# A change to a kernel

A Trainium2 kernel in raw Bass. Each change is traced through the code before it is run; then its result is given, and at the end why.

## The inputs

From the reference program:

~~~python
kernel_name = 'mk_flamingo_gated_d2_seqx_r4_f7f04f'
~~~

The reference program's inputs, by name, type and shape:

~~~text
x: float32 [1, 2048, 256]
ctx_1024: float32 [1, 1601, 256]
mask_BxS2_bf1: bool [1, 1601]
g_xattn: float32 [2]
g_ffn: float32 [2]
L0_xattn_gm: float32 [256]
L0_xattn_bm: float32 [256]
L0_xattn_gl: float32 [256]
L0_xattn_bl: float32 [256]
L0_xattn_Wq: float32 [256, 1024]
L0_xattn_Wk: float32 [256, 1024]
L0_xattn_Wv: float32 [256, 1024]
L0_xattn_Wo: float32 [1024, 256]
L0_ffn_W1: float32 [1024, 256]
L0_ffn_b1: float32 [1024]
L0_ffn_W2: float32 [256, 1024]
L0_ffn_b2: float32 [256]
L0_ffn_scale: float32 []
L1_xattn_Wq: float32 [256, 256]
L1_xattn_bq: float32 [256]
L1_xattn_Wk: float32 [256, 256]
L1_xattn_bk: float32 [256]
L1_xattn_Wv: float32 [256, 256]
L1_xattn_bv: float32 [256]
L1_xattn_Wo: float32 [256, 256]
L1_xattn_bo: float32 [256]
L1_ffn_wqkv: float32 [2, 256, 1536]
L1_ffn_q_scale: float32 [2, 64]
L1_ffn_k_scale: float32 [2, 64]
L1_ffn_wo: float32 [2, 512, 256]
L1_ffn_ln_g: float32 [2, 256]
L1_ffn_ln_b: float32 [2, 256]
L1_ffn_w1: float32 [2, 256, 1364]
L1_ffn_b1: float32 [2, 1364]
L1_ffn_w2: float32 [2, 682, 256]
L1_ffn_b2: float32 [2, 256]
~~~

## The kernel

This version passes the check below. Parts that the changes do not touch are left out, as marked.

~~~python
import numpy as np
import concourse.bass as bass
from concourse import mybir
from contextlib import ExitStack
fp32 = mybir.dt.float32
fp16 = mybir.dt.float16
bf16 = mybir.dt.bfloat16
int32 = mybir.dt.int32
ALU = mybir.AluOpType
ACT = mybir.ActivationFunctionType
AX = mybir.AxisListType
P = 128
S, D = 2048, 256
# ... lines 14 to 28 left out
LEAD = 2
ds = bass.ds
FF_SCALE = 32.0
def scaled_hi(engine, hi, x):
    return engine.tensor_scalar(hi, x, FF_SCALE, None, ALU.mult)
def scaled_lo(engine, lo, x, hi):
    return engine.scalar_tensor_tensor(out=lo, in0=x, scalar=FF_SCALE, in1=hi, op0=ALU.mult, op1=ALU.subtract)
def take_hi(engine, hi, x):
    return engine.tensor_copy(hi, x)
def take_lo(engine, lo, x, hi):
    return engine.tensor_tensor(lo, x, hi, ALU.subtract)
# ... lines 40 to 44 left out
def chunk_loop(engine, chunks, lead, body):
    lead(0, 0)
    with engine.Fori(0, chunks // 2 - 1) as cc:
# ... lines 48 to 51 left out
class Memory:
    def __init__(self, nc, ctx):
        self.nc, self.ctx, self.sems, self.free = nc, ctx, {}, []
        self.X = self.sbuf("X", [P, ST, D])
        self.ident = self.sbuf("ident", [P, P])
        self.gate = self.sbuf("gate", [P, 4])
        self.mean = self.sbuf("mean", [P, ST])
        self.rstd = self.sbuf("rstd", [P, ST])
        self.spare = self.sbuf("spare", [P, 2, 1024])
        self.PS = ctx.enter_context(nc.psum_tensor("PS", [P, 8, BANK], fp32))
    def sbuf(self, name, shape, dtype=fp32):
        return self.ctx.enter_context(self.nc.sbuf_tensor(name, shape, dtype))
    def sem(self, name):
        self.sems[name] = self.free.pop() if self.free else self.ctx.enter_context(self.nc.semaphore(name))
        return self.sems[name]
    def give_back(self, prefix, sp):
        ended = [self.sems.pop(name) for name in list(self.sems) if name.startswith(prefix)]
        for sem in ended:
# ... lines 70 to 74 left out
        sb = lambda n, s, d=fp32: own.enter_context(nc.sbuf_tensor(f"{name}_{n}", s, d))
# ... lines 76 to 165 left out
def score_maxima_dve(nc, m, dve, spans, partial, negated, at, row, scored, reduced, base_s, base_r):
    with dve.Fori(0, ST) as t:
        for s, (c0, n) in enumerate(spans):
# ... lines 169 to 182 left out
class LoraStart:
    PAIRED, GROUPS = 8, 3
    def __init__(self, nc, m, w1_d, scale_d, ident_d):
# ... lines 186 to 191 stand in the diff
            m.sem(f"b_{n}") for n in ("w1_in", "small_in", "pairs_in", "scaled"))
        self.scale_ready, self.first_done, self.first_hi, self.first_split = (
            m.sem(f"b_{n}") for n in ("scale_ready", "first", "first_hi", "first_split"))
        self.SMALL_IN, self.PAIRS_IN = (self.GROUPS + 1) * 16, 2 * self.GROUPS * 16
    def load_small(self, sp):
        n = self.PAIRED
        sp.dma_start(self.scale[:], self.scale_d.partition_broadcast(P)).then_inc(self.small_in, 16)
        for g in range(self.GROUPS):
# ... lines 200 to 213 stand in the diff
        kv_hi, kv_lo = sb("kv_hi", [P, DK, KEYS], fp16), sb("kv_lo", [P, DK, KEYS], fp16)
        aff = sb("aff", [P, 4, DK])
        valid, valid_w = sb("valid", [P, KT]), sb("valid_w", [P, KT])
        aux_k, aux_q = sb("aux_k", [P, KEYS], fp16), sb("aux_q", [P, S], fp16)
        gate_raw = sb("gate_raw", [P, 4])
        mask_in, valid_in = sb("mask", [P, CTX], mybir.dt.uint8), sb("valid_in", [P, CT], mybir.dt.uint8)
        K_hi, K_lo = ([sb(f"K_{part}{e}", [P, KEYS], fp16) for e in range(2)] for part in ("hi", "lo"))
        Q_hi, Q_lo = ([sb(f"Q_{part}{e}", [P, S], fp16) for e in range(2)] for part in ("hi", "lo"))
# ... lines 222 to 226 left out
        w_hi, w_lo = ([sb(f"w{n}_{part}", [P, DK, P], fp16) for n in "qkv"] for part in ("hi", "lo"))
        W_SCALE = 64.0
        wo = sb("wo", [P, D])
        wo_hi, wo_lo = sb("wo_hi", [P, D], fp16), sb("wo_lo", [P, D], fp16)
        heads_hi, heads_lo = sb("heads_hi", [P, S], fp16), sb("heads_lo", [P, S], fp16)
# ... lines 232 to 235 left out
        squares = [[sb(f"squares{j}{i}", [P, BANK], bf16) for i in range(4)] for j in range(2)]
        head_ones = sb("head_ones", [P, 32], bf16)
        peaks, top, bound = sb("peaks", [P, 3]), sb("top", [1, 3]), sb("bound", [1, 1])
# ... lines 239 to 245 stand in the diff
        means = [(sb("ctx_mean", [P, CT]), sb("ctx_rstd", [P, CT])), (m.mean, m.rstd)]
        ctx_tile = lambda t: probs[t // 4][:, t % 4 * D:(t % 4 + 1) * D]
# ... lines 248 to 280 left out
        w_hi_done, w_split = m.sem("a_w_hi"), m.sem("a_w_split")
# ... lines 282 to 314 left out
        def pairs(engine, pair):
            for i in range(PAIRS):
                pair(i, i % 2, i == 0, i == PAIRS - 1)
        with nc.Block() as block:
            @block.sync
            def _(sp):
                def load_w(i):
                    if i:
                        sp.wait_ge(w_split, i * 3)
# ... lines 324 to 346 left out
                lora.load_small(sp)
                for i in range(PAIRS - 1):
                    load_w(i + 1)
# ... lines 350 to 356 stand in the diff
                nc.gpsimd.memset(ones[:], 1.0)
                nc.gpsimd.memset(head_ones[:], 0.0).then_inc(ones_done, 1)
                pool.wait_ge(ones_done, 1)
                for h in range(2):
                    nc.gpsimd.memset(head_ones[64 * h:64 * h + 64, h:h + 1], 1.0).then_inc(ones_done, 1)
                def split_wo(i):
# ... lines 363 to 369 left out
                    take_lo(nc.gpsimd, wo_lo[:], wo[:], wo_hi[:]).then_inc(wo_split, 1)
                def split_heads(i, c):
# ... lines 372 to 375 left out
                    take_lo(nc.gpsimd, heads_lo[:, cols], heads_outT[:, cols], heads_hi[:, cols]).then_inc(heads_split, 1)
# ... lines 377 to 382 left out
            def _(pe):
                def project(i, u, bank):
                    if u == 0:
                        pe.wait_ge(w_split, (i + 1) * 3)
                    products = [(w_lo, kv_hi), (w_hi, kv_lo), (w_hi, kv_hi)]
                    if u < NORMS:
                        c0, n = kcols[u] if u < NKU else (LAT0 + (u - NKU) * BANK, BANK)
                        for j, (w, kv) in enumerate(products):
# ... lines 391 to 393 left out
                    else:
                        t0 = (u - NORMS) * 4
                        for t in range(t0, min(t0 + 4, KT)):
                            for j, (w, kv) in enumerate(products):
# ... lines 398 to 421 left out
                def score(i, n, e, guarded):
# ... lines 423 to 429 left out
                    for j, (k, q) in enumerate(products):
# ... lines 431 to 468 left out
                def maxima(i, e):
                    pe.wait_ge(max_cleared, i + 1)
                    for h in range(2):
                        rows = slice(64 * h, 64 * h + 64)
                        base = (i * 2 + h) * MAX_REDUCED
                        for t in range(ST):
                            queries = slice(t * P, (t + 1) * P)
                            for s, (c0, n) in enumerate(spans):
                                pe.wait_ge(max_reduced, base + (t * len(spans) + s))
                                for b in range(-(-n // BANK)):
                                    k0, w = c0 + b * BANK, min(BANK, n - b * BANK)
                                    for j, (q, k) in enumerate(((Q_hi[e], K_hi[e]), (Q_hi[e], K_lo[e]),
# ... lines 481 to 545 left out
                def turn_group(G):
                    pe.wait_ge(ln_staged, G + 1)
                    if G >= 2:
                        pe.wait_ge(ln_moved, G - 1)
                    for k in range(DK):
                        for j in range(len(GROUPS[G][1])):
                            last = nc.tensor.transpose(m.PS[:, LN_BANK + 2 * (G % 2) + k, j * P:(j + 1) * P],
                                                       staged[G % 2][:, j * D + k * P:j * D + (k + 1) * P], m.ident[:])
                    last.then_inc(ln_turned, 1)
# ... lines 555 to 568 left out
                turn_group(0)
                turn_group(1)
                first_units([0])
                turn_group(2)
                first_units([1])
                turn_group(3)
                first_units([2, 12])
                turn_group(4)
                first_units([13])
                turn_group(5)
                first_units([14, 3])
                turn_group(6)
                first_units([4])
                turn_group(7)
# ... lines 583 to 593 left out
                pairs(pe, pair)
                total(PAIRS - 1, CHUNKS - 1)
                for u, bank in enumerate(LAST_MIX_BANKS):
# ... lines 597 to 602 left out
            def _(act):
                def move_group(G):
                    act.wait_ge(ln_turned, G + 1)
                    if G >= 2:
                        act.wait_ge(ln_split, G - 1)
                    kind, tiles, c0 = GROUPS[G]
                    n = len(tiles) * P
                    for k in range(DK):
                        for out in (turned_kv(G, k)[:, 0:n], kv_hi[:, k, c0:c0 + n]):
                            last = nc.scalar.activation(out, m.PS[:, LN_BANK + 2 * (G % 2) + k, 0:n], ACT.Identity,
                                                        scale=aff[:, 2 * kind, k:k + 1], bias=aff[:, 2 * kind + 1, k:k + 1])
                    last.then_inc(ln_moved, 1)
# ... lines 615 to 670 left out
                move_group(0)
                move_group(1)
# ... lines 673 to 675 left out
                move_group(2)
                take_first([1])
                move_group(3)
                take_first([2])
                move_group(4)
                move_group(5)
                take_first([3])
                move_group(6)
                take_first([4])
                move_group(7)
# ... lines 686 to 689 left out
                pairs(act, pair)
# ... lines 691 to 693 left out
                    nc.scalar.activation(heads_hi[:, cols], heads_outT[:, cols], ACT.Copy).then_inc(last_hi, 1)
                nc.scalar.preload_act_table(ACT.Sqrt)
                act.wait_ge(lora.w1_in, 16)
# ... lines 697 to 702 stand in the diff
                def chain(ins):
                    steps[0] += 1
                    ins.then_inc(ln_step, 1)
# ... lines 706 to 739 left out
                def stage(G):
                    if G >= 2:
                        dve.wait_ge(ln_turned, G - 1)
                    kind, tiles, _ = GROUPS[G]
                    mean, rstd = means[kind]
                    for j, t in enumerate(tiles):
                        x = m.X[:, t, :] if kind else ctx_tile(t)
                        last = nc.vector.tensor_scalar(staged[G % 2][:, j * D:(j + 1) * D], x, mean[:, t:t + 1], rstd[:, t:t + 1],
                                                       ALU.subtract, ALU.mult)
                    last.then_inc(ln_staged, 1)
# ... lines 750 to 760 left out
                def split_weight(i, j):
# ... lines 762 to 764 left out
                    if j % 2 == 0:
                        nc.vector.tensor_scalar(w_hi[w][:], wqkv[w][:], W_SCALE, None, ALU.mult).then_inc(w_hi_done, 1)
                        return
                    dve.wait_ge(w_hi_done, i * 3 + w + 1)
                    nc.vector.scalar_tensor_tensor(out=w_lo[w][:], in0=wqkv[w][:], scalar=W_SCALE, in1=w_hi[w][:],
                                                   op0=ALU.mult, op1=ALU.subtract).then_inc(w_split, 1)
# ... lines 771 to 815 left out
                def invert(i, c, j):
                    if j < PARTS:
                        dve.wait_ge(totalled, i * CHUNKS + (c + 1))
                        part = slice(j * P, (j + 1) * P)
                        nc.vector.reciprocal(inverse[:, part], m.PS[:, TOTAL, part]).then_inc(inverted, 1)
# ... lines 821 to 839 left out
                def scale_half(j):
                    part = slice(j * 2 * P, (j + 1) * 2 * P)
# ... lines 842 to 845 left out
                    nc.vector.tensor_tensor(heads, heads, inverse[:, part], ALU.mult).then_inc(heads_done, 1)
                    dve.wait_ge(last_hi, j + 1)
                    take_lo(nc.vector, heads_lo[:, cols], heads, heads_hi[:, cols]).then_inc(last_split, 1)
# ... lines 849 to 915 left out
                stage(0)
                stage(1)
# ... lines 918 to 922 left out
                stage(2)
# ... lines 924 to 929 left out
                stage(3)
                invert_second()
                stage(4)
# ... lines 933 to 939 left out
                stage(5)
                take_first([2, 12])
                split_group(4)
                stage(6)
# ... lines 944 to 946 left out
                stage(7)
# ... lines 948 to 965 left out
                dve.wait_ge(lora.small_in, lora.SMALL_IN)
                nc.vector.tensor_scalar(lora.scale[:], lora.scale[:], FF_SCALE, None, ALU.mult).then_inc(lora.scale_ready, 1)
                dve.wait_ge(bounded, 1)
                pairs(dve, pair)
# ... lines 970 to 990 left out
                def norm_first():
                    dve.wait_ge(root_done, 4)
                    chain(nc.vector.reciprocal(m.rstd[:, 0:4], head_work[:, 7, :]))
                    nc.vector.tensor_scalar(first[:], m.X[:, 0, :], m.mean[:, 0:1], m.rstd[:, 0:1],
                                            ALU.subtract, ALU.mult).then_inc(lora.first_done, 1)
                    dve.wait_ge(lora.first_done, 1)
                    take_hi(nc.vector, first_parts[:, 0, :], first[:]).then_inc(lora.first_hi, 1)
                    dve.wait_ge(lora.first_hi, 1)
                    take_lo(nc.vector, first_parts[:, 1, :], first[:], first_parts[:, 0, :]).then_inc(lora.first_split, 1)
                for u, bank in enumerate(LAST_MIX_BANKS):
# ... lines 1001 to 1007 stand in the diff
def lora_ffn(nc, m, lora, b1_d, w2_d, b2_d, prefetch):
    CH = S // BANK
    ROWS = lora.GROUPS * lora.PAIRED
    UPDATES = (0, 2, 1, 3, 4, 5, 6, 7)
    with ExitStack() as own:
        sb = lambda n, s, d=fp32: own.enter_context(nc.sbuf_tensor(f"b_{n}", s, d))
        W1T, W2T = lora.W1T, sb("W2T", [P, HT, D])
        b1, b2, scale, pairs = sb("b1", [P, HT]), sb("b2", [P, 2, D]), lora.scale, lora.pairs
# ... lines 1016 to 1019 left out
        blocks1, blocks2 = sb("blocks1", [ROWS, 4, D], fp16), sb("blocks2", [ROWS, 4, 4, D // 4], fp16)
        hidden = [sb(f"hidden{i}", [P, BANK]) for i in range(4)]
        hidden_hi, hidden_lo = ([sb(f"hidden_{part}{i}", [P, HT, BANK], fp16) for i in range(2)] for part in ("hi", "lo"))
        W1_hi, W2_hi, yT_hi = sb("W1_hi", [P, DK, H], fp16), sb("W2_hi", [P, HT, D], fp16), sb("yT_hi", [P, DK, S], fp16)
        W1_lo, W2_lo, yT_lo = sb("W1_lo", [P, DK, H], fp16), sb("W2_lo", [P, HT, D], fp16), sb("yT_lo", [P, DK, S], fp16)
        out_b = [sb(f"out{i}", [P, BANK]) for i in range(2)]
        w2_in, loaded, scaled = m.sem("b_w2_in"), m.sem("b_loaded"), lora.scaled
        stats_done, ln_step, root_wanted, root_done = (m.sem(f"b_{n}") for n in ("stats", "ln_step", "root_wanted", "root_done"))
        staged_done, turned, moved = (m.sem(f"b_{n}") for n in ("staged", "turned", "moved"))
        blocked, outer, updated = (m.sem(f"b_{n}") for n in ("blocked", "outer", "updated"))
        up, acted, down, biased, added = (m.sem(f"b_{n}") for n in ("up", "acted", "down", "biased", "added"))
        w_hi, w_split, y_hi, y_split, hid_hi, hidden_split = (
            m.sem(f"b_{n}") for n in ("w_hi", "w_split", "y_hi", "y_split", "hid_hi", "hidden_split"))
        LN_BANKS, DOWN = (4, 6, 6, 6), 4
        with nc.Block() as block:
            @block.sync
            def _(sp):
                sp.dma_start(W2T[:], w2_d).then_inc(w2_in, 16)
# ... lines 1038 to 1041 left out
            @block.gpsimd
            def _(pool):
                for t in range(HT):
# ... lines 1045 to 1052 stand in the diff
                    pe.wait_ge(staged_done, g + 1)
                    if g == 2:
                        pe.wait_ge(updated, 8)
                    if g == 3:
                        pe.wait_ge(moved, 3)
                    for k in range(DK):
                        for j in range(4):
                            last = nc.tensor.transpose(m.PS[:, LN_BANKS[g] + k, j * P:(j + 1) * P],
                                                       staged[g % 2][:, j, k * P:(k + 1) * P], m.ident[:])
                    last.then_inc(turned, 1)
                def outer1():
                    pe.wait_ge(blocked, 1)
                    for u in UPDATES[0:4]:
                        k, i = u // 2, 2 * (u % 2)
                        nc.tensor.matmul(m.PS[:, u, :], pairs[:, 1, k * P:(k + 1) * P],
                                         blocks1[:, i:i + 2, :].rearrange("p i d -> p (i d)"), start=True, stop=True).then_inc(outer, 1)
                def outer2():
                    pe.wait_ge(blocked, 5)
                    pe.wait_ge(moved, 2)
                    for r in range(4):
                        for half in range(2):
                            last = nc.tensor.matmul(m.PS[:, 4 + r, half * D:(half + 1) * D], pairs[:, 1, half * P:(half + 1) * P],
                                                    blocks2[:, r].rearrange("p i a -> p (i a)"), start=True, stop=True)
                        last.then_inc(outer, 1)
                def raise_tiles(c, tiles):
                    pe.wait_ge(y_split, c + 1)
                    for t in tiles:
                        pe.wait_ge(w_split, t + 1)
                        if c == 0 and t < 4:
                            pe.wait_ge(updated, UPDATES.index(t) + 1)
                        if c * HT + t >= 4:
                            pe.wait_ge(acted, c * HT + (t - 3))
                        for k in range(DK):
                            cols, tokens = slice(t * P, (t + 1) * P), slice(c * BANK, (c + 1) * BANK)
                            last = split_matmul(nc, m.PS[:, t % 4, :], (W1_hi[:, k, cols], W1_lo[:, k, cols]),
                                                (yT_hi[:, k, tokens], yT_lo[:, k, tokens]), k == 0, k == DK - 1)
                        last.then_inc(up, 1)
                def lower(c):
                    pe.wait_ge(w_split, HT + 1)
                    for u in range(2):
                        pe.wait_ge(hidden_split, (c + 1) * HT)
                        if c:
                            pe.wait_ge(biased, c * 2)
                        for t in range(2):
                            tokens = slice((2 * u + t) * P, (2 * u + t + 1) * P)
                            for h in range(HT):
                                last = split_matmul(nc, m.PS[:, DOWN + u, t * D:(t + 1) * D],
# ... lines 1100 to 1119 stand in the diff
                    act.wait_ge(turned, g + 1)
                    if g >= 2:
                        act.wait_ge(y_split, g - 1)
                    for k in range(DK):
                        last = nc.scalar.activation(yT[g % 2][:, k, :], m.PS[:, LN_BANKS[g] + k, :], ACT.Copy)
                    last.then_inc(moved, 1)
                def take_w1_hi(j):
# ... lines 1127 to 1129 left out
                    nc.scalar.activation(W1_hi[:, k, cols], W1T[:, k, cols], ACT.Copy).then_inc(w_hi, 1)
                def gelus(c, tiles):
                    for t in tiles:
                        n = c * HT + t
                        act.wait_ge(up, n + 1)
                        if n >= 4:
# ... lines 1136 to 1144 stand in the diff
                nc.scalar.activation(W2T[:], W2T[:], ACT.Copy, scale=FF_SCALE).then_inc(scaled, 1)
                act.wait_ge(root_wanted, 1)
                nc.scalar.activation(work[:, 7, :], work[:, 6, :], ACT.Sqrt).then_inc(root_done, 1)
                nc.scalar.preload_act_table(ACT.Gelu)
                act.wait_ge(loaded, 32)
                gelus(0, range(LEAD))
                move_group(1)
                gelus(0, range(LEAD, HT // 2))
                act.wait_ge(updated, 8)
                nc.scalar.activation(W2_hi[:], W2T[:], ACT.Copy).then_inc(w_hi, 1)
# ... lines 1155 to 1162 stand in the diff
            def _(dve):
                steps = [0]
                def chain(ins):
# ... lines 1166 to 1186 left out
                def stage(g):
                    if g >= 2:
                        dve.wait_ge(turned, g - 1)
                    for j in range(4):
                        t = g * 4 + j
                        last = nc.vector.tensor_scalar(staged[g % 2][:, j, :], m.X[:, t, :], m.mean[:, t:t + 1],
                                                       m.rstd[:, t:t + 1], ALU.subtract, ALU.mult)
                    last.then_inc(staged_done, 1)
                def place_blocks1():
                    dve.wait_ge(lora.pairs_in, lora.PAIRS_IN)
                    nc.vector.tensor_tensor(blocks1[:], pairs[:, 0:1, :].to_broadcast([ROWS, 4, D]),
                                            lora.mask[:, 0:4].unsqueeze(2).to_broadcast([ROWS, 4, D]),
                                            ALU.mult).then_inc(blocked, 1)
                def place_blocks2():
                    for r in range(4):
                        nc.vector.tensor_tensor(
                            blocks2[:, r], pairs[:, 0:1, :].rearrange("p o (a r) -> p o r a", r=4)[:, :, r, :].to_broadcast([ROWS, 4, D // 4]),
                            lora.mask[:, 4:8].unsqueeze(2).to_broadcast([ROWS, 4, D // 4]), ALU.mult).then_inc(blocked, 1)
                def update(places):
                    for j in places:
                        u = UPDATES[j]
                        dve.wait_ge(outer, j + 1)
                        w = (W1T[:, u // 2, (u % 2) * BANK:(u % 2 + 1) * BANK] if u < 4 else
                             W2T[:, 2 * (u - 4):2 * (u - 4) + 2, :].rearrange("p t o -> p (t o)"))
                        nc.vector.scalar_tensor_tensor(out=w, in0=m.PS[:, u, :], scalar=scale[:], in1=w,
                                                       op0=ALU.mult, op1=ALU.add).then_inc(updated, 1)
                def split_tokens(c):
                    tokens = slice(c * BANK, (c + 1) * BANK)
                    dve.wait_ge(moved, c + 1)
                    take_hi(nc.vector, yT_hi[:, :, tokens], yT[c % 2][:]).then_inc(y_hi, 1)
                    dve.wait_ge(y_hi, c + 1)
                    take_lo(nc.vector, yT_lo[:, :, tokens], yT[c % 2][:], yT_hi[:, :, tokens]).then_inc(y_split, 1)
                def split_tiles(c, tiles):
                    for t in tiles:
                        n = c * HT + t
# ... lines 1222 to 1226 left out
                        take_lo(nc.vector, hidden_lo[c % 2][:, t, :], hidden[t % 4][:],
                                hidden_hi[c % 2][:, t, :]).then_inc(hidden_split, 1)
                def output(c):
# ... lines 1230 to 1235 left out
                                                       op1=ALU.add).then_inc(biased, 1)
                    for u in range(2):
                        dve.wait_ge(biased, c * 2 + (u + 1))
# ... lines 1239 to 1246 stand in the diff
                split_tokens(0)
                update(range(2, 4))
                statistics()
                place_blocks2()
                invert_root()
                stage(1)
                split_tiles(0, range(LEAD))
                dve.wait_ge(scaled, 2)
# ... lines 1255 to 1270 stand in the diff
CH_HEADS, CH_D = 16, 16
GROUP = 4
LH, LD = 8, 64
INNER = LH * LD
class ProjectionWeights:
    SIGNALS = ("w_in", "qkv_scaled", "qkv_hi", "qkv_split")
    PIECES = [(k, slice(c * BANK, (c + 1) * BANK)) for c in range(3) for k in range(DK)]
    def __init__(self, nc, m, sources):
        self.nc, self.sources = nc, sources
        self.hi, self.lo = m.sbuf("qkv_hi", [P, DK, 3 * INNER], fp16), m.sbuf("qkv_lo", [P, DK, 3 * INNER], fp16)
# ... lines 1281 to 1283 left out
    def split(self, pool, raw, l):
# ... lines 1285 to 1289 left out
        for i, (k, cols) in enumerate(self.PIECES):
            pool.wait_ge(s["qkv_scaled"], l * n + i + 1)
            take_hi(nc.gpsimd, self.hi[:, k, cols], raw[:, k, cols]).then_inc(s["qkv_hi"], 1)
        for i, (k, cols) in enumerate(self.PIECES):
            pool.wait_ge(s["qkv_hi"], l * n + i + 1)
            take_lo(nc.gpsimd, self.lo[:, k, cols], raw[:, k, cols], self.hi[:, k, cols]).then_inc(s["qkv_split"], 1)
def add_projected(nc, m, name, src, w, bias, gate):
    with ExitStack() as own:
        sb = lambda n, s, d=fp32: own.enter_context(nc.sbuf_tensor(f"{name}_{n}", s, d))
# ... lines 1299 to 1373 left out
class ContextInputs:
    def __init__(self, nc, m, own, sources):
        sb = lambda n, s: own.enter_context(nc.sbuf_tensor(f"c_{n}", s, fp32))
# ... lines 1377 to 1381 left out
    def load(self, sp):
        ctxT_d, wq_d, wk_d, wv_d, bqk_d, bv_d = self.sources
        sp.dma_start(self.cT[:].rearrange("p (k n) -> p k n", k=DK), ctxT_d).then_inc(self.loaded, 16)
        for i, w_d in enumerate((wq_d, wk_d, wv_d)):
# ... lines 1386 to 1388 left out
def narrow_attention(nc, m, ci, rows_d, wo_d, bo_d, q_parts, k_parts, pw):
    SCALE = CH_D ** -0.5
    with ExitStack() as own:
        sb = lambda n, s, d=fp32: own.enter_context(nc.sbuf_tensor(f"c_{n}", s, d))
# ... lines 1393 to 1395 left out
        with ExitStack() as inner:
# ... lines 1397 to 1399 left out
            Kop = [si(f"Kop{i}", [P, CTX], fp16) for i in range(2)]
            Qop = [si(f"Qop{i}", [P, S], fp16) for i in range(2)]
            MAX_ROWS, OPERANDS = (32, 96), 12 * 16
            rows_in, ops_in = m.sem("c_rows_in"), [m.sem(f"c_ops_in{i}") for i in range(2)]
            def load_k(sp, h):
                row = 16 * (h % 8)
                for r, part in ((0, 0), (16, 1), (48, 0)):
                    for half in range(2):
                        sp.dma_start(Kop[h % 2][64 * half + r:64 * half + r + 16, :],
                                     k_parts[part][row:row + 16, h // 8, :]).then_inc(ops_in[h % 2], 16)
            def load_q(sp, h):
                row = 16 * (h % 8)
                for r, part in ((0, 0), (16, 0), (48, 1)):
                    for half in range(2):
                        sp.dma_start(Qop[h % 2][64 * half + r:64 * half + r + 16, :],
                                     q_parts[part][row:row + 16, h // 8, :]).then_inc(ops_in[h % 2], 16)
            with ExitStack() as proj:
                sp_ = lambda n, s, d=fp32: proj.enter_context(nc.sbuf_tensor(f"c_{n}", s, d))
                cT, w, bqk, bv = ci.cT[:].rearrange("p (k n) -> p k n", k=DK), ci.w, ci.bqk, ci.bv
                hi = [sp_("qh", [P, 2, S], fp16), sp_("kh", [P, 2, CTX], fp16)]
                lo = [sp_("ql", [P, 2, S], fp16), sp_("kl", [P, 2, CTX], fp16)]
# ... lines 1421 to 1440 left out
                with nc.Block() as block:
                    @block.sync
                    def _(sp):
# ... lines 1444 to 1449 left out
                        for qk, n_done in ((1, NK), (0, NU)):
                            sp.wait_ge(low_done, n_done)
                            parts, kept = (k_parts, kept_k) if qk else (q_parts, kept_q)
                            sp.dma_start(parts[0], hi[qk][:]).then_inc(kept, 16)
                            sp.dma_start(parts[1], lo[qk][:]).then_inc(kept, 16)
# ... lines 1455 to 1470 left out
                    def _(pe):
# ... lines 1472 to 1484 left out
                        def turn_group(g):
                            pe.wait_ge(staged_done, g + 1)
                            if g >= 2:
                                pe.wait_ge(x_moved, g - 1)
                            for k in range(DK):
                                for j in range(4):
                                    last = nc.tensor.transpose(m.PS[:, TURN_BANK + 2 * (g % 2) + k, j * P:(j + 1) * P],
                                                               staged[g % 2][:, j, k * P:(k + 1) * P], m.ident[:])
                            last.then_inc(x_turned, 1)
# ... lines 1494 to 1521 left out
                        turn_group(0)
                        project(range(NK - 2, NK))
                        turn_group(1)
                        for g in range(4):
                            project(range(NK + 2 * g, NK + 2 * g + 2))
                            if g + 2 < 4:
                                turn_group(g + 2)
# ... lines 1529 to 1538 left out
                    def _(act):
# ... lines 1540 to 1550 left out
                        def move_group(g):
                            act.wait_ge(x_turned, g + 1)
                            for k in range(DK):
                                last = nc.scalar.activation(xT[:, k, g * BANK:(g + 1) * BANK],
                                                            m.PS[:, TURN_BANK + 2 * (g % 2) + k, :], ACT.Copy)
                            last.then_inc(x_moved, 1)
# ... lines 1557 to 1563 left out
                        move_group(0)
                        take(range(NK - 2, NK))
                        move_group(1)
                        for g in range(4):
                            take(range(NK + 2 * g, NK + 2 * g + 2))
                            if g + 2 < 4:
                                move_group(g + 2)
                    @block.vector
                    def _(dve):
# ... lines 1573 to 1600 left out
                        def stage(g):
                            if g >= 2:
                                dve.wait_ge(x_turned, g - 1)
                            for j in range(4):
                                t = g * 4 + j
                                last = nc.vector.tensor_scalar(staged[g % 2][:, j, :], m.X[:, t, :], m.mean[:, t:t + 1],
                                                               m.rstd[:, t:t + 1], ALU.subtract, ALU.mult)
                            last.then_inc(staged_done, 1)
# ... lines 1609 to 1612 left out
                        stage(0)
                        low(range(3, NK - 2))
                        stage(1)
                        low(range(NK - 2, NK))
                        nc.vector.tensor_scalar(bqk[:, 0, :], bqk[:, 0, :], SCALE, None, ALU.mult).then_inc(bq_scaled, 1)
                        stage(2)
                        dve.wait_ge(bq_scaled, 1)
                        low(range(NK, NK + 2))
                        stage(3)
# ... lines 1622 to 1831 left out
class LayerWeights:
    def __init__(self, sb):
        self.tables, self.scales = sb("tables", [P, 2, ST, 2, LD]), sb("scales", [P, 2, 2, LD])
        self.masks, self.wo = sb("masks", [P, 2, 2 * P]), sb("wo", [P, 4, D])
        self.w1_hi, self.w1_lo = sb("w1_hi", [P, DK, 2, GT, P], fp16), sb("w1_lo", [P, DK, 2, GT, P], fp16)
        self.w2_hi, self.w2_lo = sb("w2_hi", [P, GT, D], fp16), sb("w2_lo", [P, GT, D], fp16)
# ... lines 1838 to 1844 left out
def load_ffn(sp, wm, w, l, s):
    for dst, src in ((wm.b1, w["b1"]), (wm.b2, w["b2"].partition_broadcast(P)), (wm.aff, w["aff"])):
        sp.dma_start(dst[:], src).then_inc(s["ffn_in"], 16)
    for part in range(W1_PARTS + W2_PARTS):
        if part >= RAW:
            sp.wait_ge(s["w_split"], l * (W1_PARTS + W2_PARTS) + part - RAW + 1)
        raw = wm.raw[part % RAW]
        if part < W1_PARTS:
            dst, src = raw[:].rearrange("p (k a n) -> p k a n", k=DK, a=2), w["w1"][:, :, :, part, :]
        else:
            t = 2 * (part - W1_PARTS)
            dst, src = raw[:].rearrange("p (t n) -> p t n", t=2), w["w2"][:, t:t + 2, :]
        sp.dma_start(dst, src).then_inc(s[f"raw{part % RAW}_in"], 16)
def windowed_attention(nc, m, name, Z, tn, pw, wm, w, l, s):
    base = l * ST
    with ExitStack() as own:
        sb = lambda n, sh, d=fp32: own.enter_context(nc.sbuf_tensor(f"{name}_{n}", sh, d))
# ... lines 1862 to 1864 left out
        zw_hi, zw_lo = ([sb(f"zw_{part}{i}", [P, DK, P], fp16) for i in range(Z_RING)] for part in ("hi", "lo"))
# ... lines 1866 to 1882 left out
        def after(engine, sem, count):
            if count > 0:
                engine.wait_ge(s[sem], count)
        with nc.Block() as block:
# ... lines 1887 to 1890 left out
            def _(pe):
                def score(w):
# ... lines 1893 to 1901 left out
                    for c in range(4):
                        for e in range(2):
# ... lines 1904 to 1909 left out
                            else:
                                for j, sl in enumerate((last_slot, slot)):
# ... lines 1912 to 2130 left out
            def _(dve):
# ... lines 2132 to 2198 left out
                def split_weights(part):
                    n = l * (W1_PARTS + W2_PARTS) + part + 1
                    dve.wait_ge(s[f"raw{part % RAW}_in"], 16 * (l * ((W1_PARTS + W2_PARTS) // RAW) + part // RAW + 1))
                    if part < W1_PARTS:
                        raw = wm.raw[part % RAW][:].rearrange("p (k a n) -> p k a n", k=DK, a=2)
                        hi, lo = wm.w1_hi[:, :, :, part, :], wm.w1_lo[:, :, :, part, :]
                    else:
                        t = 2 * (part - W1_PARTS)
                        raw = wm.raw[part % RAW][:].rearrange("p (t n) -> p t n", t=2)
                        hi, lo = wm.w2_hi[:, t:t + 2, :], wm.w2_lo[:, t:t + 2, :]
                    scaled_hi(nc.vector, hi, raw).then_inc(s["w_hi"], 1)
                    dve.wait_ge(s["w_hi"], n)
                    scaled_lo(nc.vector, lo, raw, hi).then_inc(s["w_split"], 1)
# ... lines 2212 to 2221 left out
                for w in range(ST + 1):
# ... lines 2223 to 2252 left out
                    if w == ST - 1:
                        tn.stage(dve, l, 0)
# ... lines 2255 to 2259 left out
            def _(pool):
# ... lines 2261 to 2273 left out
                def split_input(w):
# ... lines 2275 to 2280 left out
                    take_lo(nc.gpsimd, lo[:], x, hi[:]).then_inc(s["in_split"], 1)
# ... lines 2282 to 2327 left out
FFN_SIGNALS = LN_PARTS + ("up", "acted", "gated", "hid_hi", "hidden_split", "down", "biased", "f_added", "ffn_in", "raw0_in",
                          "raw1_in", "raw2_in", "w_hi", "w_split", "b1_scaled")
CH = S // BANK
DOWN_BANK = 4
class ShiftedNorm:
    SHIFT_BANKS, H_BANKS = (0, 1, 6, 6), (0, 6, 6, 6)
    def __init__(self, nc, m, sb, Z, shift, wm, s):
# ... lines 2335 to 2339 left out
        self.hT_hi, self.hT_lo = ([sb(f"hT_{part}{i}", [P, DK, BANK], fp16) for i in range(2)] for part in ("hi", "lo"))
        self.steps = 0
    def after(self, engine, sem, count):
        if count > 0:
            engine.wait_ge(self.s[sem], count)
# ... lines 2345 to 2356 left out
        first = 1 if c == 0 else 0
# ... lines 2358 to 2408 left out
    def stage(self, dve, l, c):
        nc = self.nc
        dve.wait_ge(self.s["root_done"], l * CH + c + 1)
        self.chain(dve, nc.vector.reciprocal(self.rstd[:], self.work[:, 7, :]))
        for j in range(4):
            x = self.shifted[c % 2][:, j, :]
            last = nc.vector.tensor_scalar(x, x, self.mean[:, j:j + 1], self.rstd[:, j:j + 1], ALU.subtract, ALU.mult)
        last.then_inc(self.s["staged"], 1)
    def split_h(self, dve, l, c):
# ... lines 2418 to 2422 left out
        take_lo(nc.vector, self.hT_lo[c % 2][:], self.hT[:], self.hT_hi[c % 2][:]).then_inc(self.s["h_split"], 1)
def shifted_ffn(nc, m, name, Z, tn, pw, wm, tables, after_it, l, s, out_d=None):
    base = l * CH
    with ExitStack() as own:
        sb = lambda n, sh, d=fp32: own.enter_context(nc.sbuf_tensor(f"{name}_{n}", sh, d))
# ... lines 2428 to 2431 left out
        hidden_hi, hidden_lo = ([sb(f"hidden_{part}{i}", [P, GT, BANK], fp16) for i in range(2)] for part in ("hi", "lo"))
        gelus = [sb(f"gelu{i}", [P, BANK]) for i in range(2)]
# ... lines 2434 to 2440 left out
        def after(engine, sem, count):
            if count > 0:
                engine.wait_ge(s[sem], count)
        with nc.Block() as block:
# ... lines 2445 to 2462 left out
            def _(pe):
                def raise_tiles(c, tiles):
                    pe.wait_ge(s["h_split"], base + c + 1)
                    for t in tiles:
                        pe.wait_ge(s["w_split"], l * (W1_PARTS + W2_PARTS) + t + 1)
# ... lines 2468 to 2474 left out
                def lower(c):
                    pe.wait_ge(s["w_split"], (l + 1) * (W1_PARTS + W2_PARTS))
                    for u in range(2):
                        pe.wait_ge(s["hidden_split"], (base + c + 1) * GT)
                        after(pe, "biased", (base + c) * 2)
                        for t in range(2):
                            tokens = slice((2 * u + t) * P, (2 * u + t + 1) * P)
                            for h in range(GT):
                                last = split_matmul(nc, m.PS[:, DOWN_BANK + u, t * D:(t + 1) * D],
                                                    (hidden_hi[c % 2][:, h, tokens], hidden_lo[c % 2][:, h, tokens]),
                                                    (w2_hi[:, h, :], w2_lo[:, h, :]), h == 0, h == GT - 1)
                        last.then_inc(s["down"], 1)
                raise_tiles(0, range(LEAD))
                for c in range(CH):
                    raise_tiles(c, range(LEAD, GT - 2))
# ... lines 2490 to 2492 left out
                    if c + 1 < CH:
                        raise_tiles(c + 1, range(LEAD))
                    if c + 2 < CH:
                        tn.shift_half(pe, l, c + 2)
                    lower(c)
# ... lines 2498 to 2500 left out
            def _(act):
                def gelu(c, t):
                    act.wait_ge(s["up"], (base + c) * (2 * GT) + 2 * t + 1)
                    after(act, "gated", (base + c) * GT + t - 1)
                    nc.scalar.activation(gelus[t % 2][:], m.PS[:, 2 * (t % 2) + 1, :], ACT.Gelu,
                                         bias=b1[:, 1, t:t + 1], scale=1 / FF_SCALE).then_inc(s["acted"], 1)
                tn.root(act, l, 1)
                for t in range(LEAD):
                    gelu(0, t)
                for c in range(CH):
                    for t in range(LEAD, GT - 2):
# ... lines 2512 to 2516 left out
                    if c + 1 < CH:
                        for t in range(LEAD):
# ... lines 2519 to 2524 left out
            def _(dve):
                def gate(c, t):
# ... lines 2527 to 2530 left out
                    nc.vector.scalar_tensor_tensor(out=hidden[t % 2][:], in0=m.PS[:, 2 * (t % 2), :], scalar=b1[:, 0, t:t + 1],
                                                   in1=gelus[t % 2][:], op0=ALU.add, op1=ALU.mult).then_inc(s["gated"], 1)
# ... lines 2533 to 2537 left out
                    take_lo(nc.vector, hidden_lo[c % 2][:, t, :], hidden[t % 2][:],
# ... lines 2539 to 2599 left out
        sb = lambda n, sh, d=fp32: own.enter_context(nc.sbuf_tensor(f"d_{n}", sh, d))
# ... lines 2601 to 2633 left out
def flamingo_blocks(nc, d):
    q_parts = [nc.dram_tensor(f"q_part{i}", (P, DK, S), fp16, kind="Internal").ap() for i in range(2)]
    k_parts = [nc.dram_tensor(f"k_part{i}", (P, DK, CTX), fp16, kind="Internal").ap() for i in range(2)]
    layers = [{n: d[f"l1f_{n}{l}"] for n in LAYER_INPUTS} for l in range(DEPTH)]
    with ExitStack() as ctx:
        m = Memory(nc, ctx)
        lora = LoraStart(nc, m, d["l0f_w1"], d["l0f_scale"], d["ident"])
# ... lines 2641 to 2717 left out
~~~

## The check

Each version is built for the chip and then run in the instruction-level simulator with its race detector on. The run must end, and the outputs must be finite and agree with the reference within bounds. A version can fail by a data race, a semaphore race, a deadlock, NaN or inf, wrong values, a read of memory that it has not written, or a refusal by the build. The simulator fills memory that was never written with NaN and refuses most reads of bytes that still belong to an earlier tile.

## Change 1, to the kernel above

~~~diff
--- before.py
+++ after.py
@@ -186,6 +186,7 @@
         self.nc, self.w1_d, self.scale_d, self.ident_d = nc, w1_d, scale_d, ident_d
         rows = self.GROUPS * self.PAIRED
         self.W1T = m.spare[:]
+        self.parts = m.sbuf("lora_parts", [P, 2, D], fp16)
         self.pairs = m.sbuf("lora_pairs", [rows, 2, D], fp16)
         self.mask, self.scale = m.sbuf("lora_mask", [rows, 8]), m.sbuf("lora_scale", [P, 1])
         self.w1_in, self.small_in, self.pairs_in, self.scaled = (
@@ -200,14 +201,12 @@
             sp.dma_start(self.mask[g * n:(g + 1) * n, :], self.ident_d[0:n, 0:8]).then_inc(self.small_in, 16)
     def load_weight(self, sp):
         sp.dma_start(self.W1T, self.w1_d).then_inc(self.w1_in, 16)
-    def lay_pairs(self, sp, parts):
+    def lay_pairs(self, engine, o):
         n = self.PAIRED
-        sp.wait_ge(self.first_split, 1)
-        for g, chosen in enumerate(((0, 1), (1, 0), (0, 0))):
-            for o, part in enumerate(chosen):
-                sp.dma_start(self.pairs[g * n:(g + 1) * n, o, :],
-                             parts[1 + o:1 + o + 2 * n:2, part, :]).then_inc(self.pairs_in, 16)
-        sp.wait_ge(self.pairs_in, self.PAIRS_IN)
+        engine.wait_ge(self.first_split, 1)
+        for g, part in enumerate(((0, 1, 0), (1, 0, 0))[o]):
+            engine.dma_start(self.pairs[g * n:(g + 1) * n, o, :],
+                             self.parts[1 + o:1 + o + 2 * n:2, part, :]).then_inc(self.pairs_in, 16)
 def context_attention(nc, m, lora, x_d, ident_d, gates_d, ctx_d, mask_d, valid_d, aux_k_d, aux_q_d, affines_d, wq_d, wk_d, wv_d, wo_d):
     with ExitStack() as own:
         sb = lambda n, s, d=fp32: own.enter_context(nc.sbuf_tensor(f"a_{n}", s, d))
@@ -239,7 +238,7 @@
         passed = sb("passed", [1, 2])
         spans = [(0, 4 * BANK), (4 * BANK, KEYS - 4 * BANK)]
         partial, negated = sb("partial", [P, len(spans), 2, ST]), sb("negated", [P, ST])
-        first, first_parts = sb("first", [P, D]), sb("first_parts", [P, 2, D], fp16)
+        first, first_parts = sb("first", [P, D]), lora.parts
         head_stats, head_work = sb("head_stats", [P, 4, 6]), sb("head_work", [P, 8, 4])
         stats = [sb(f"stats{i}", [P, n, 6]) for i, n in enumerate((CT, ST))]
         work = [sb(f"work{i}", [P, 8, n]) for i, n in enumerate((CT, ST))]
@@ -350,7 +349,7 @@
                     load_wo(i)
                 load_wo(PAIRS - 1)
                 lora.load_weight(sp)
-                lora.lay_pairs(sp, first_parts)
+                lora.lay_pairs(sp, 0)
             @block.gpsimd
             def _(pool):
                 nc.gpsimd.memset(ctx_tile(CT - 1), 0.0).then_inc(tail_cleared, 1)
@@ -697,6 +696,7 @@
                 nc.scalar.activation(lora.W1T, lora.W1T, ACT.Copy, scale=FF_SCALE).then_inc(lora.scaled, 1)
                 act.wait_ge(root_wanted, 4)
                 nc.scalar.activation(head_work[:, 7, :], head_work[:, 6, :], ACT.Sqrt).then_inc(root_done, 1)
+                lora.lay_pairs(nc.scalar, 1)
             @block.vector
             def _(dve):
                 steps = [0]
@@ -1001,7 +1001,7 @@
                     add(PAIRS - 1, u, bank)
                     if u == 1:
                         measure_first()
-                    if u == 3:
+                    if u == 2:
                         norm_first()
 H = 1024
 HT = H // P
@@ -1045,8 +1045,6 @@
                     cols = slice(t * P, (t + 1) * P)
                     pool.wait_ge(w_hi, 2 if t < HT // 2 else 4)
                     take_lo(nc.gpsimd, W1_lo[:, :, cols], W1T[:, :, cols], W1_hi[:, :, cols]).then_inc(w_split, 1)
-                pool.wait_ge(w_hi, 5)
-                take_lo(nc.gpsimd, W2_lo[:], W2T[:], W2_hi[:]).then_inc(w_split, 1)
             @block.tensor
             def _(pe):
                 def turn_group(g):
@@ -1100,20 +1098,20 @@
                                                     (hidden_hi[c % 2][:, h, tokens], hidden_lo[c % 2][:, h, tokens]),
                                                     (W2_hi[:, h, :], W2_lo[:, h, :]), h == 0, h == HT - 1)
                         last.then_inc(down, 1)
+                turn_group(0)
                 outer1()
-                turn_group(0)
                 raise_tiles(0, range(HT // 2))
                 turn_group(1)
                 outer2()
                 for c in range(CH):
                     raise_tiles(c, range(LEAD if c else HT // 2, HT))
+                    if c == 1:
+                        turn_group(3)
                     if c + 1 < CH:
                         raise_tiles(c + 1, range(LEAD))
+                    lower(c)
                     if c == 0:
                         turn_group(2)
-                    lower(c)
-                    if c == 0:
-                        turn_group(3)
             @block.scalar
             def _(act):
                 def move_group(g):
@@ -1136,9 +1134,9 @@
                             act.wait_ge(hidden_split, n - 3)
                         nc.scalar.activation(hidden[t % 4][:], m.PS[:, t % 4, :], ACT.Gelu, bias=b1[:, t:t + 1],
                                              scale=1 / FF_SCALE).then_inc(acted, 1)
+                move_group(0)
                 take_w1_hi(0)
                 take_w1_hi(1)
-                move_group(0)
                 take_w1_hi(2)
                 take_w1_hi(3)
                 act.wait_ge(w2_in, 16)
@@ -1155,8 +1153,8 @@
                 gelus(0, range(HT // 2, HT))
                 gelus(1, range(LEAD))
                 move_group(2)
+                gelus(1, range(LEAD, HT))
                 move_group(3)
-                gelus(1, range(LEAD, HT))
                 for c in range(2, CH):
                     gelus(c, range(HT))
             @block.vector
@@ -1239,8 +1237,8 @@
                         x = m.X[:, c * 4 + 2 * u:c * 4 + 2 * u + 2, :].rearrange("p t d -> p (t d)")
                         nc.vector.scalar_tensor_tensor(out=x, in0=out_b[u][:], scalar=m.gate[:, 2:3], in1=x,
                                                        op0=ALU.mult, op1=ALU.add).then_inc(added, 1)
+                stage(0)
                 place_blocks1()
-                stage(0)
                 dve.wait_ge(scaled, 1)
                 dve.wait_ge(lora.scale_ready, 1)
                 update(range(2))
@@ -1255,16 +1253,19 @@
                 split_tokens(1)
                 update(range(4, 8))
                 split_tiles(0, range(LEAD, HT // 2))
-                stage(2)
+                dve.wait_ge(w_hi, 5)
+                take_lo(nc.vector, W2_lo[:], W2T[:], W2_hi[:]).then_inc(w_split, 1)
                 split_tiles(0, range(HT // 2, HT))
                 split_tiles(1, range(LEAD))
+                stage(2)
                 stage(3)
-                split_tokens(2)
                 dve.wait_ge(loaded, 32)
                 output(0)
-                split_tokens(3)
+                split_tokens(2)
                 for c in range(1, CH):
                     split_tiles(c, range(LEAD, HT))
+                    if c == 1:
+                        split_tokens(3)
                     if c + 1 < CH:
                         split_tiles(c + 1, range(LEAD))
                     output(c)
~~~

### Trace

1. The diff, in order.
 - LoraStart: new `self.parts`, `[P, 2, D]` fp16, 1024 B per partition, allocated through `m.sbuf`.
 - `lay_pairs(engine, o)`: issues three DMAs for one half `o`. The closing `sp.wait_ge(self.pairs_in, ...)` is gone.
 - `first_parts` becomes `lora.parts`.
 - SP calls `lay_pairs(sp, 0)` and ScalarE calls `lay_pairs(nc.scalar, 1)`.
 - `norm_first` runs at u == 2 instead of 3.
 - Pool loses `W2_lo` and its increment of `w_split`.
 - PE: `turn_group(0)` goes before `outer1`. `turn_group(2)` goes after `lower(0)`. `turn_group(3)` goes into c == 1.
 - ScalarE: `move_group(0)` is earlier, and `move_group(3)` comes after `gelus(1, range(LEAD, HT))`.
 - DVE: `stage(0)` is first. The `W2_lo` split is added with an increment of `w_split`. `stage(2)`, `split_tokens(2)` and `split_tokens(3)` move.

2. Part choice. The old pairs (0,1), (1,0), (0,0) give 0,1,0 for o = 0 and 1,0,0 for o = 1. The new tuples `((0, 1, 0), (1, 0, 0))[o]` match them. Sources and destination rows are otherwise the same.

3. Can anything read `pairs` too early, now that SP does not wait for its DMAs? The six DMAs add 6·16 = 96 to `pairs_in`, and `PAIRS_IN` is 2·3·16 = 96. `place_blocks1` starts with `dve.wait_ge(lora.pairs_in, lora.PAIRS_IN)`. The Trainium skill's DMA page warns that intermediate values of a shared semaphore say nothing about which bytes have landed. The full sum needs every increment from both queues, so it does prove landing. PE reads `pairs` after `blocked` 1, which follows that wait.

4. Can the source bytes be reused while a DMA still reads them? `first_parts` was in the `own` stack and is now in `m`, so a DMA still in flight at the block's end reads memory that stays allocated. Both engines wait for `first_split` 1 before issuing, and DVE writes both halves before that. The extra 1024 B live longer. A total cannot be formed from the printed lines.

5. `norm_first` at u == 2. It waits for `root_done` 4. ScalarE produces it after `root_wanted` 4, with the W1 scaling in front. `measure_first` is called at u == 1, before the new place, and the ScalarE lines printed from `w1_in` to the sqrt wait for nothing from u == 2 or 3. The bodies of `measure_first` and `add` are left out. The rstd, first, hi, lo chain keeps its waits. No cycle appears. ScalarE's added wait for `first_split` comes after its own sqrt increment, so DVE is not held by it.

6. PE's opening. `turn_group(0)` writes banks 4 and 5, and `outer1` writes banks 0 to 3. `outer2` writes banks 4 to 7 after `pe.wait_ge(moved, 2)`, hence after both groups were copied out. `stage(0)` feeds `staged_done` 1, then `turned` 1, then `moved` 1, and none of them needs `blocked`.

7. Groups 2 and 3.
 - DVE runs `stage(2)` (`turned` ≥ 1) and `stage(3)` (`turned` ≥ 2), then `output(0)`. PE runs `raise_tiles(1, range(LEAD))`, `lower(0)`, which needs `hidden_split` 8, then `turn_group(2)` with `staged_done` 3 and `updated` 8.
 - ScalarE `move_group(2)` takes `turned` 3 and gives `moved` 3, and `split_tokens(2)` follows.
 - ScalarE then runs tiles 2 to 7 of chunk 1. Its last has n = 15 and waits for `hidden_split` 12, which DVE reaches inside `split_tiles(1, range(LEAD, HT))`.
 - PE `turn_group(3)` waits for `moved` 3, so banks 6 and 7 have been read. ScalarE `move_group(3)` needs `turned` 4 and `y_split` 2. DVE `split_tokens(3)` needs `moved` 4.
 - PE's raise of chunk 2 needs `y_split` 3, already given. Chunk 3 needs 4, given in DVE's c == 1 trip. The order has no cycle on the printed lines.

8. The `W2_lo` data. The new DVE instruction reads `W2T`, which DVE updated itself. `W2_hi` is covered by `dve.wait_ge(w_hi, 5)`, whose fifth increment is ScalarE's after `updated` 8. All operands are in SBUF and legal for DVE. `lower` waits for `w_split` HT + 1 = 9, the total of eight Pool increments and one DVE increment. That wait still covers everything.

9. The smaller waits on `w_split`. PE has `pe.wait_ge(w_split, t + 1)` in `raise_tiles`. In the old code Pool made all nine increments in its own order, `W1_lo` tiles 0 to 7 and then `W2_lo`, so value t + 1 meant tile t. Now DVE also adds 1. Can DVE's addition come before Pool's last tiles?

10. What DVE has behind it at that point. It has run `split_tiles(0, range(LEAD, HT // 2))`, so tiles 0 to 3 were raised, which needed `w_split` 4, that is four Pool tiles. `updated` 8 comes through `outer2`, which PE issues after `raise_tiles(0, range(HT // 2))` and `turn_group(1)`. That again implies only `w_split` 4. `w_hi` 5 is ScalarE's and says nothing about Pool's tiles 4 to 7. Pool's tiles 4 to 7 wait only for `w_hi` 4, and no printed wait of DVE, PE or ScalarE before this place requires Pool to have done them.

11. A run by hand. Pool has finished tiles 0 to 6, so its count is 7. DVE finishes `W2_lo`, and `w_split` reads 8. PE's wait for t = 7 (`w_split` ≥ 8) passes, and the matmuls read `W1_lo[:, k, 896:1024]` while Pool may still write it. At the other end, the wait for t = 4 (≥ 5) can be met by DVE's increment with tile 4 not split.

12. Could the usual timing close it? Pool normally gets through eight small splits well before DVE reaches its place, so values would probably be right. That is timing, not an ordering. The two increments come from different engines with nothing between them, and the waits for 5 to 8 can be met by either. Does a later line repair this? `lower`'s wait for 9 comes after those reads.

13. Weighing. The moves of groups, banks and DMAs close on their waits. The fault is the second incrementer of `w_split`: PE's partial waits can be met by Pool's or DVE's increment. This ambiguity is in the ordering on every schedule. The access conflict on `W1_lo` is its consequence and would be the other possible label. The race detector is expected to report a semaphore race.

Verdict before the run: it fails with a semaphore race (chance of passing: 6 in 100).

### Result

The version failed with a semaphore race.

~~~text
SemaphoreRace: DVE (I-67060) increments semaphore 191:b_w_split from 8 to 9 and is not ordered after PE (I-66199)'s wait for it >= 5, which can be met by Pool (I-66122) (incremented it to 5) and also by this update: on hardware the wait may pass after either.
~~~

## Trying a fix

Steps 9 to 11 and 13 found this: `b_w_split` is `w_split`, Pool's fifth increment and DVE's `W2_lo` increment can each satisfy PE's `>= 5`. DVE's increment needs an order behind Pool's eight, which one wait supplies without another semaphore.

~~~diff
--- before.py
+++ after.py
@@ -1255,4 +1255,5 @@
                 split_tiles(0, range(LEAD, HT // 2))
                 dve.wait_ge(w_hi, 5)
+                dve.wait_ge(w_split, HT)
                 take_lo(nc.vector, W2_lo[:], W2T[:], W2_hi[:]).then_inc(w_split, 1)
                 split_tiles(0, range(HT // 2, HT))
~~~

Only Pool can bring `w_split` to 8, so DVE's increment follows every increment that PE's waits for 1 to 8 count. `lower` still waits for 9. Pool's eight tiles need at most `w_hi` 4, already given before `w_hi` 5, so the new wait closes no cycle. No memory or semaphore is added. The remaining risk is a second fault hidden behind this one, in the moved groups or the unawaited pair DMAs; their printed waits close. Chance of passing: 88 in 100.

The patched version passed the check.

The run confirms that the fault is gone and that the new wait closes no deadlock; the patched version was not run on a chip. The patch cures the fault: DVE's increment is ordered behind Pool's eight. It gives up the overlap of the `W2_lo` split with Pool's remaining tiles. The forecast's "unawaited pair DMAs" holds only for the engines that issue them: in `place_blocks1` DVE waits for all six with `dve.wait_ge(lora.pairs_in, lora.PAIRS_IN)`.

## Why change 1 failed

By the checker's rule, a wait must not be meetable by an update ordered neither after it nor after the increments it counts. Before the change, Pool's own order protected these waits.

Values could be wrong on a chip (not run): if DVE's increment precedes tile 4's, PE can read unsplit `W1_lo` columns. The Trainium skill's architecture overview says engines run in parallel and synchronize only through semaphores.

The trace in hindsight. The trace's verdict was right. Step 9 decided it, by asking whether DVE's increment can precede Pool's last tiles. Step 10 showed that only four Pool tiles are guaranteed, and step 11's case of t = 4 is the wait that the checker reported. The counts hold on recount: 8 + 1 = 9, tile 7 is columns 896 to 1024, and `pairs_in` is 6·16 = 96. Step 12's view that Pool usually finishes first was a guess; the failing run's count agrees with it for that run. Steps 4 and 5 rested partly on left-out lines. The patched version keeps the moved groups, the two-queue DMAs and the longer-lived `parts`, which settles those doubts for the checker only.

To carry over. When work moves to another engine but keeps incrementing the same semaphore, check every smaller wait on it, not only the wait for the full total: each threshold must still be reachable only by the increments it stands for.
